# A change to a kernel

A Trainium2 kernel in raw Bass. Each change is traced through the code before it is run; then its result is given, and at the end why.

## The inputs

From the reference program:

~~~python
kernel_name = 'mk_vit_tower_postln_d2_tok_img256_r4_d77a67'
~~~

The reference program's inputs, by name, type and shape:

~~~text
x: float32 [8, 1, 1024, 64]
L0_tok_d_gamma_batched: float32 [1024, 1024]
L0_tok_Wq: float32 [64, 64]
L0_tok_bq: float32 [64]
L0_tok_Wk: float32 [64, 64]
L0_tok_bk: float32 [64]
L0_tok_Wv: float32 [64, 64]
L0_tok_bv: float32 [64]
L0_tok_Wo: float32 [64, 64]
L0_tok_bo: float32 [64]
L0_tok_prelu_a: float32 []
L0_attn_in_proj_w: float32 [256, 64]
L0_attn_conv_w: float32 [128, 1, 4]
L0_attn_conv_b: float32 [128]
L0_attn_sel_w: float32 [48, 128]
L0_attn_dt_w: float32 [128, 16]
L0_attn_dt_b: float32 [128]
L0_attn_A: float32 [128, 16]
L0_attn_D_param: float32 [128]
L0_attn_out_w: float32 [64, 128]
L0_ffn_gate_w: float32 [64, 16]
L0_ffn_gate_b: float32 [16]
L0_ffn_w1: float32 [16, 64, 128]
L0_ffn_w2: float32 [16, 64, 128]
L0_ffn_w3: float32 [16, 128, 64]
L1_attn_w_qkv: float32 [192, 64]
L1_attn_w_proj: float32 [64, 64]
L1_attn_b_proj: float32 [64]
L1_attn_rel_bias: float32 [127]
L1_ffn_route_id: int32 [64]
L1_ffn_Wi: float32 [128, 64]
L1_ffn_bi: float32 [128]
L1_ffn_Wr: float32 [2, 16, 128, 128]
L1_ffn_br: float32 [2, 16, 128]
L1_ffn_Ws: float32 [2, 1, 128, 128]
L1_ffn_bs: float32 [2, 1, 128]
L1_ffn_Wo: float32 [64, 128]
L1_ffn_bo: float32 [64]
~~~

## The kernel

This version passes the check below. Parts that the changes do not touch are left out, as marked.

~~~python
from contextlib import ExitStack
import numpy as np
import concourse.bass as bass
from concourse import mybir
F32 = mybir.dt.float32
BF16 = mybir.dt.bfloat16
I32 = mybir.dt.int32
ALU = mybir.AluOpType
ACT = mybir.ActivationFunctionType
AX = mybir.AxisListType
P = 128
B, T, D = 8, 1024, 64
PAIRS = B // 2
NT = T // P
CH = 512
NC = T // CH
NCH = 256
NN = T // NCH
E = 128
NS = 16
NX = 16
HID = 128
WS, H, HD = 64, 8, 8
NW = T // WS
LAYERS = 2
EPS = 1e-5
SUM_STEPS = 6
WCOL = HID + 1
# ... lines 29 to 37 stand in the diff
    gated=4 * NX, summed=4 * (NX - 1),
    q_zero=2, aq_ps=NC, ak_ps=NC, av_ps=2, q_blocks=2 * NC, k_blocks=H, k_blocks_late=H, v_blocks=4, att_ps=NW, biased=NW, row_max=NW,
    shifted=NW, att_exp=NW, probT_ps=NW, probT_sb=NW, pv_ps=NW, normed=NW, outT_ps=NW // 2, outT_sb=NW // 2,
    proj_ps=NW // 2,
    f_in_ps=2, f0_ready=2, l0_ps=2, l1_ps=2, l0_first=1, l0_second=1, l1_first=1, l1_second=1,
    r_ready=3 * NC, squared=4 * NN, var_ps=4 * NN, rstd=4 * NN, h_ready=4 * NN,
)
def build_tower(nc, i, out):
    with ExitStack() as ctx:
        def sb(name, shape, dt=F32):
            return ctx.enter_context(nc.sbuf_tensor(name, shape, dt))
        sem = {n: ctx.enter_context(nc.semaphore(n)) for n in PER}
        loaded = ctx.enter_context(nc.semaphore("loaded"))
        zeroed = ctx.enter_context(nc.semaphore("zeroed"))
        fold_ps = ctx.enter_context(nc.semaphore("fold_ps"))
        fold_sb = ctx.enter_context(nc.semaphore("fold_sb"))
        mix_loaded = ctx.enter_context(nc.semaphore("mix_loaded"))
        decay_loaded = [ctx.enter_context(nc.semaphore(f"decay_loaded{s}")) for s in range(NT)]
        table_loaded = ctx.enter_context(nc.semaphore("table_loaded"))
# ... lines 57 to 62 stand in the diff
        dve_chain = ctx.enter_context(nc.semaphore("dve_chain"))
        act_chain = ctx.enter_context(nc.semaphore("act_chain"))
        pair_done = ctx.enter_context(nc.semaphore("pair_done"))
        decayT = sb("decayT", [P, NT, T])
        wq_bd = sb("wq_bd", [P, P])
        wk_bd = sb("wk_bd", [P, P])
        wvo_bd = sb("wvo_bd", [P, P])
        wvT = sb("wvT", [D, D])
# ... lines 71 to 77 stand in the diff
        w_dt = sb("w_dt", [P, E])
        gate_bd = sb("gate_bd", [P, 2 * NX])
        w_a = sb("w_a", [P, 2, NX, HID], BF16)
        w_b = sb("w_b", [P, 2, NX, HID], BF16)
        w_c = [sb(f"w_c{g}", [P, 2, NX, HID], BF16) for g in range(2)]
        to_model = sb("to_model", [P, NX + 4, D])
        w3 = to_model[:, 0:NX]
        foT, out_wT = to_model[:, NX], to_model[:, NX + 1]
        projT = to_model[:, NX + 2:NX + 4]
# ... lines 87 to 91 left out
        table_dram = nc.dram_tensor("routed_table", (P, LAYERS, NX, WCOL), F32, kind="Internal").ap()
        consts = sb("consts", [P, i["consts"].shape[1]])
        pick = sb("pick", [P, 2 * NS], BF16)
        route = sb("route", [1, B * NT], I32)
        ident = consts[:, 0:P]
        centre = consts[:, P:2 * P]
        average = consts[:, 2 * P:3 * P]
        head_mask = consts[:, 3 * P:3 * P + H]
        order = consts[:, 3 * P + H:3 * P + H + NX]
        VEC = {n: k for k, n in enumerate(i["vec_names"])}
# ... lines 102 to 110 stand in the diff
        h = [even, odd, even, odd, even]
# ... lines 112 to 118 stand in the diff
        dt = steps[:, 0:2 * T].rearrange("p (g t) -> p g t", g=2)
        u = steps[:, 2 * T:4 * T].rearrange("p (g t) -> p g t", g=2)
# ... lines 121 to 130 stand in the diff
        x_b = xc[:, 1, :].bitcast(BF16).rearrange("p (g t) -> p g t", g=2)
        x_part = zs[:, 0, :].bitcast(BF16).rearrange("p (k t) -> p k t", k=2)
        x_left = zs[:, 1, :]
        logits, logits2, hit, pick1, pick2, gates = [
            scratch[:, 8 + k // 4, (k % 4) * 256:(k % 4 + 1) * 256].rearrange("p (g e) -> p g e", e=NX)
# ... lines 136 to 146 left out
        ps = ctx.enter_context(nc.psum_tensor("ps", [P, 8, CH], F32))
        def banks(k, n=2):
            return ps[:, k:k + n, :].rearrange("p a b -> p (a b)")
# ... lines 150 to 158 left out
        def att_out(m):
            return xc[:, 1, (m % 2) * P:(m % 2 + 1) * P]
        def att_outT(m):
            return zs[:, 1, (m % 2) * P:(m % 2 + 1) * P]
        kb = scratch[:, 0:8].rearrange("p a (w h k) -> p (a w) h k", w=2, h=H)
        def dA_slot(k):
            return scratch[:, k % 2]
        def dbu_slot(k):
            return scratch[:, 2 + k % 2]
        def c_slot(k):
            return scratch[:, 4 + k % 2]
        def hs_slot(k):
# ... lines 171 to 176 stand in the diff
            return scratch[:, 2 * l + g]
        RES_BANK = (0, 0, 6, 4)
        VAR_BANKS = ((2, 3, 4, 5), (2, 3, 4, 5), (0, 1, 2, 3), (6, 7, 2, 3))
        def norm_chunk(bank, c):
            return banks(bank)[:, c * NCH:(c + 1) * NCH]
        def res_bias(k):
            return (None, None, out_bias[:, 0:1], out_bias[:, 1:2])[k]
        R_COUNT = (0, NC, 2 * NC, 2 * NC)
        def at(pair, name, n):
            return pair * PER[name] + n
# ... lines 187 to 191 left out
        def _(sp):
            sp.wait_ge(zeroed, 1)
            for dst, src in [(wq_bd[0:D, 0:D], i["wq"]), (wq_bd[D:P, D:P], i["wq"]),
                             (wk_bd[0:D, 0:D], i["wk"]), (wk_bd[D:P, D:P], i["wk"]),
                             (vec[:, :], i["vec"]), (rows[:, :], i["rows"]),
                             (wvT[:, :], i["wvT"]), (wo_tok[:, :], i["wo_tok"]),
                             (sel_dt[:, :], i["sel_dt"]), (dt_wT[:, :], i["dt_wT"]), (consts[:, :], i["consts"])]:
                sp.dma_start(dst, src).then_inc(mix_loaded, 16)
            sp.dma_start(xT[:, :], i["x_first"]).then_inc(sem["x_loaded"], 16)
# ... lines 201 to 207 stand in the diff
                (aq_bd[0:D, 0:D], i["aqT"]), (aq_bd[D:P, D:P], i["aqT"]),
                (ak_bd[0:D, 0:D], i["akT"]), (ak_bd[D:P, D:P], i["akT"]),
                (av_bd[0:D, 0:D], i["avT"]), (av_bd[D:P, D:P], i["avT"]),
# ... lines 211 to 214 left out
            sp.dma_start(table_dram, table).then_inc(sem["stored"], 16)
            def move(pair, more):
                sp.wait_ge(sem["h_ready"], at(pair, "h_ready", NN))
                sp.wait_ge(sem["stored"], 16)
                if more:
                    sp.dma_start(xT[:, :], i["x_next"][:, bass.ts(pair, T)]).then_inc(sem["x_loaded"], 16)
# ... lines 221 to 228 left out
                sp.dma_start(out[:, bass.ts(pair, T)], h[4][:, :]).then_inc(sem["stored"], 16)
# ... lines 230 to 232 left out
            sp.wait_ge(sem["stored"], 16 * (PAIRS + 1))
        @block.gpsimd
        def _(pool):
            pool.memset(wq_bd[:, :], 0.0)
            pool.memset(wk_bd[:, :], 0.0)
            pool.memset(gate_bd[:, :], 0.0)
            pool.memset(aq_bd[:, :], 0.0)
# ... lines 240 to 250 stand in the diff
                pool.tensor_tensor(wsT[:, l, :], wsT[:, l, :], ident, ALU.add).then_inc(shared_ready, 1)
            pool.wait_ge(mix_loaded, 16 * MIX_LOADS)
            pool.wait_ge(shared_ready, LAYERS)
            for l in range(LAYERS):
                t = table[:, l, :, 0:HID]
                pool.tensor_tensor(t, t, wsT[:, l, :].unsqueeze(1).to_broadcast([P, NX, HID]), ALU.add)
# ... lines 257 to 262 stand in the diff
            for k in range(1, SUM_STEPS):
                half //= 2
                pool.wait_ge(out_centred, k)
                pool.tensor_tensor(out_sum[:, :, 0:half], out_sum[:, :, 0:half], out_sum[:, :, half:2 * half],
                                   ALU.add).then_inc(out_centred, 1)
            pool.wait_ge(out_centred, SUM_STEPS)
            pool.tensor_scalar(out_sum[:, :, 0], out_sum[:, :, 0], 1.0 / D, 1.0, ALU.mult, ALU.mult)\
                .then_inc(out_centred, 1)
            pool.wait_ge(out_centred, SUM_STEPS + 1)
            pool.tensor_tensor(to_model[:, :, :], to_model[:, :, :],
                               out_sum[:, :, 0:1].to_broadcast([P, NX + 4, D]),
                               ALU.subtract).then_inc(out_centred, 1)
            pool.wait_ge(table_ready, LAYERS)
            pool.wait_ge(w12_loaded, 16 * 4)
            for m in range(2):
                w = w12[m].rearrange("p a b -> p (a b)").rearrange("p (e c) -> p e c", e=NX)
                left = scratch[:, 10:12].rearrange("p a b -> p (a b)").rearrange("p (e c) -> p e c", e=NX)
                pool.tensor_scalar(w_a[:, m], w, 1.0, 1.0, ALU.mult, ALU.mult).then_inc(w12_split, 1)
                pool.wait_ge(w12_split, 5 * m + 1)
                pool.tensor_tensor(left, w, w_a[:, m], ALU.subtract).then_inc(w12_split, 1)
                pool.wait_ge(w12_split, 5 * m + 2)
                pool.tensor_scalar(w_b[:, m], left, 1.0, 1.0, ALU.mult, ALU.mult).then_inc(w12_split, 1)
                pool.wait_ge(w12_split, 5 * m + 3)
                pool.tensor_tensor(w_c[0][0:D, m], left[0:D], w_b[0:D, m], ALU.subtract)
                pool.tensor_scalar(w_c[1][0:D, m], w_a[0:D, m], 1.0, 1.0, ALU.mult, ALU.mult).then_inc(w12_split, 1)
                pool.wait_ge(w12_split, 5 * m + 4)
                pool.tensor_tensor(w_c[1][D:P, m], left[D:P], w_b[D:P, m], ALU.subtract)
# ... lines 290 to 295 stand in the diff
                        pool.wait_ge(sem["scanned"], at(pair, "scanned", k + 1))
                        pool.wait_ge(sem["c_sb"], at(pair, "c_sb", k + 1))
                        if k >= 3:
                            pool.wait_ge(sem["y_summed"], at(pair, "y_summed", k - 2))
                        pool.tensor_tensor(hc_slot(k), hs_slot(k), c_slot(k),
                                           ALU.mult).then_inc(sem["hc_ready"], 1)
                own, other = slice(D, P), slice(0, D)
                pool.wait_ge(sem["x_low"], at(pair, "x_low", NN))
                pool.tensor_tensor(x_b[other, 1, :], x_left[own], x_part[own, 1, :],
                                   ALU.subtract)
                pool.tensor_scalar(x_a[own, 1, :], x_part[own, 0, :], 1.0, 1.0, ALU.mult, ALU.mult)
# ... lines 307 to 309 left out
                for k in range(4, 4 * NX):
# ... lines 311 to 315 left out
                    pool.tensor_tensor(a, a, gated_out(k), ALU.add).then_inc(sem["summed"], 1)
                for w in range(NW):
# ... lines 318 to 320 left out
                    pool.tensor_tensor(
# ... lines 322 to 324 left out
                        ALU.subtract).then_inc(sem["shifted"], 1)
        @block.tensor
        def _(pe):
# ... lines 328 to 332 left out
            pe.matmul(ps[:, 2, 0:E], sel_dt[:, :], dt_wT[:, :], start=True, stop=True).then_inc(fold_ps, 1)
            pe.wait_ge(fold_sb, 1)
            with pe.Fori(0, PAIRS) as pair:
                mm = pe.matmul
# ... lines 337 to 342 left out
                for c in range(NC):
                    mm(ps[:, c, :], wq_bd[:, :], xT[:, c * CH:(c + 1) * CH], start=True, stop=True)\
                        .then_inc(sem["q_ps"], 1)
                pe.wait_ge(pair_done, pair + 1)
                for c in range(NC):
                    mm(ps[:, 2 + c, :], wk_bd[:, :], xT[:, c * CH:(c + 1) * CH], start=True, stop=True)\
                        .then_inc(sem["k_ps"], 1)
                for t in range(NT):
                    m = mm(ps[:, 6 + t // 4, (t % 4) * P:(t % 4 + 1) * P], xT[:, t * P:(t + 1) * P], wvo_bd[:, :],
                           start=True, stop=True)
                    if t % 4 == 3:
                        m.then_inc(sem["vw_ps"], 1)
                def scores(k):
                    g, s = divmod(k, NT)
                    half = slice(D * g, D * g + D)
                    pe.wait_ge(sem["qk_sb"], at(pair, "qk_sb", 2 * NC))
                    if k >= 2:
                        pe.wait_ge(sem["masked"], at(pair, "masked", k - 1))
                    for c in range(NC):
                        m = mm(ps[:, 2 * (k % 2) + c, :], qk[half, 1, s * P:(s + 1) * P],
                               qk[half, 0, c * CH:(c + 1) * CH], start=True, stop=True)
                    m.then_inc(sem["scores"], 1)
# ... lines 365 to 415 stand in the diff
                        m = mm(ps[:, 2 * (k % 2) + c, :], pick[:, n:n + 1].to_broadcast([P, P]),
                               bc[:, g, c * CH:(c + 1) * CH], start=True, stop=True)
# ... lines 418 to 423 stand in the diff
                        m = mm(ps[:, 4 + c, :], pick[:, NS + n:NS + n + 1].to_broadcast([P, P]),
                               bc[:, g, c * CH:(c + 1) * CH], start=True, stop=True)
                    m.then_inc(sem["c_ps"], 1)
                def sum_states(k):
# ... lines 428 to 434 stand in the diff
                        m = mm(ps[:, 6 + c, :], ident, hc_slot(k)[:, c * CH:(c + 1) * CH],
                               start=(n == 0), stop=(n == NS - 1))
                    m.then_inc(sem["y_summed"], 1)
                LAG = 2
                spread_b(0)
                for k in range(2 * NS + LAG):
                    if k + 1 < 2 * NS:
                        spread_b(k + 1)
                    if k < 2 * NS:
                        spread_c(k)
                    if k == 2 * NS + LAG - 1:
                        pe.wait_ge(sem["dbu_ready"], at(pair, "dbu_ready", 2 * NS))
# ... lines 447 to 464 left out
                def hidden(k):
# ... lines 466 to 471 left out
                    cols = slice(c * CH, (c + 1) * CH)
# ... lines 473 to 477 left out
                pe.wait_ge(w12_split, 10)
# ... lines 479 to 493 left out
                pe.wait_ge(sem["summed"], at(pair, "summed", 4 * (NX - 1)))
                for t in range(NT):
                    m = mm(ps[:, t // 4, (t % 4) * P:(t % 4 + 1) * P],
                           acc[:, t, :, :].rearrange("p a b -> p (a b)"), ident, start=False, stop=True,
                           skip_group_check=True)
# ... lines 499 to 517 left out
                def att_scores(w):
                    c = w // (NW // NC)
                    pe.wait_ge(sem["q_blocks"], at(pair, "q_blocks", 2 * NC if w else 2))
# ... lines 521 to 546 left out
                def att_out_turn(m_):
                    pe.wait_ge(sem["normed"], at(pair, "normed", 2 * m_ + 2))
                    pe.transpose(ps[:, 4 + m_ % 2, 3 * P:4 * P], att_out(m_), ident).then_inc(sem["outT_ps"], 1)
                def att_proj(m_):
                    pe.wait_ge(sem["outT_sb"], at(pair, "outT_sb", m_ + 1))
                    for ww in range(2):
                        col = (2 * m_ + ww) * WS
                        for g in range(2):
                            m = mm(ps[D * g:D * g + D, 6 + col // CH, col % CH:col % CH + WS], projT[:, ww, :],
                                   att_outT(m_)[:, g * WS:(g + 1) * WS], start=False, stop=True,
                                   skip_group_check=True)
# ... lines 558 to 599 left out
        def _(act):
# ... lines 601 to 612 left out
            act.activation(w_dt[:, :], ps[:, 2, 0:E], ACT.Copy).then_inc(fold_sb, 1)
            with act.Fori(0, PAIRS) as pair:
                count[0] = 0
                def then(ins):
                    link(act, act_chain, per, pair, count, ins)
                def norm(k):
                    for c in range(NN):
# ... lines 620 to 622 left out
                        act.activation(sq[:, c * NCH:(c + 1) * NCH], norm_chunk(RES_BANK[k], c), ACT.Square,
                                       bias=res_bias(k) if k >= 2 else 0.0).then_inc(sem["squared"], 1)
                    for c in range(NN):
                        cols = slice(c * NCH, (c + 1) * NCH)
                        act.wait_ge(sem["var_ps"], at(pair, "var_ps", NN * k + c + 1))
                        then(act.activation(rs[:, cols], ps[:, VAR_BANKS[k][c], 0:NCH], ACT.Ln, bias=v("eps")))
                        act.activation(rs[:, cols], rs[:, cols], ACT.Exp, scale=-0.5).then_inc(sem["rstd"], 1)
                for c in range(NC):
                    act.wait_ge(sem["q_ps"], at(pair, "q_ps", c + 1))
                    act.activation(qk[:, 0, c * CH:(c + 1) * CH], ps[:, c, :], ACT.Identity, bias=v("bq"))\
                       .then_inc(sem["qk_sb"], 1)
                for c in range(NC):
# ... lines 635 to 666 stand in the diff
                        act.wait_ge(sem["hc_ready"], at(pair, "hc_ready", k - 1))
                    act.activation(c_slot(k), banks(4), ACT.Copy).then_inc(sem["c_sb"], 1)
                norm(0)
                act.wait_ge(sem["top_diff"], at(pair, "top_diff", 1))
                act.activation(g2[:, :], g2[:, :], ACT.Exp).then_inc(sem["top_exp"], 1)
                for k in range(4 * NX):
# ... lines 673 to 675 left out
                    act.activation(scratch[:, k % 2, 0:CH], ps[:, k % 2, :], ACT.Silu).then_inc(sem["silu_ready"], 1)
# ... lines 677 to 679 left out
                for hh in range(H):
                    act.activation(kb[:, 0:NW // 2, hh, :], ps[:, 2, :].rearrange("p (a b) -> p a b", b=WS), ACT.Copy,
                                   scale=head_mask[:, hh:hh + 1]).then_inc(sem["k_blocks"], 1)
                for c in range(NC):
                    act.wait_ge(sem["aq_ps"], at(pair, "aq_ps", c + 1))
                    for g in range(2):
                        half = slice(D * g, D * g + D)
                        act.activation(qb[half, NW // 2 * c:NW // 2 * (c + 1), D * g:D * g + WS],
                                       ps[half, c, :].rearrange("p (a b) -> p a b", b=WS), ACT.Copy,
                                       scale=float(HD) ** -0.5).then_inc(sem["q_blocks"], 1)
                for s in range(NW + 4):
                    if s < NW:
# ... lines 692 to 694 left out
                        act.activation(att_prob(s), att_shift(s), ACT.Exp).then_inc(sem["att_exp"], 1)
                    if 0 <= s - 1 < NW:
# ... lines 697 to 700 left out
                        act.activation(att_probT(w), ps[:, 2 + w % 2, :], ACT.Copy).then_inc(sem["probT_sb"], 1)
# ... lines 702 to 709 left out
                for g in range(2):
                    act.wait_ge(sem["f_in_ps"], at(pair, "f_in_ps", g + 1))
                    act.activation(ffn_in(0, g), banks(2 * g), ACT.Relu, bias=v("bi")).then_inc(sem["f0_ready"], 1)
# ... lines 713 to 722 left out
        def _(dve):
            dve.wait_ge(padded, 1)
# ... lines 725 to 728 left out
            with dve.Fori(0, PAIRS) as pair:
                count, per = [0], DVE_CHAIN
                def then(ins):
                    link(dve, dve_chain, per, pair, count, ins)
                def norm(k):
                    for c in range(NN):
                        cols = slice(c * NCH, (c + 1) * NCH)
                        r = norm_chunk(RES_BANK[k], c)
                        dve.wait_ge(sem["rstd"], at(pair, "rstd", NN * k + c + 1))
                        if k >= 2:
                            dve.scalar_tensor_tensor(out=h[k + 1][:, cols], in0=r, scalar=res_bias(k), in1=rs[:, cols],
                                                     op0=ALU.add, op1=ALU.mult).then_inc(sem["h_ready"], 1)
                        else:
                            dve.tensor_tensor(h[k + 1][:, cols], r, rs[:, cols], ALU.mult)\
                               .then_inc(sem["h_ready"], 1)
                        if k == 0:
                            dve.wait_ge(sem["h_ready"], at(pair, "h_ready", c + 1))
                            then(dve.tensor_copy(x_part[:, 0, cols], h[1][:, cols]))
                            then(dve.tensor_tensor(x_left[:, cols], h[1][:, cols], x_part[:, 0, cols], ALU.subtract))
                            dve.tensor_copy(x_part[:, 1, cols], x_left[:, cols]).then_inc(sem["x_low"], 1)
                for c in range(2):
                    dve.wait_ge(sem["vw_ps"], at(pair, "vw_ps", c + 1))
# ... lines 751 to 808 stand in the diff
                for k in range(2 * NS):
                    g, n = divmod(k, NS)
                    if k + 1 < 2 * NS:
# ... lines 812 to 815 left out
                        dve.wait_ge(sem["hc_ready"], at(pair, "hc_ready", k - 2))
                    dve.tensor_tensor_scan(hs_slot(k), dA_slot(k), dbu_slot(k), 0.0,
                                           ALU.mult, ALU.add).then_inc(sem["scanned"], 1)
# ... lines 819 to 828 stand in the diff
                dve.tensor_copy(x_a[0:D, 0, :], x_part[0:D, 0, :])
                dve.tensor_copy(x_b[0:D, 0, :], x_part[0:D, 0, :])
                dve.tensor_copy(x_a[D:P, 0, :], x_part[0:D, 1, :])
                dve.tensor_tensor(x_b[D:P, 0, :], x_left[0:D], x_part[0:D, 1, :], ALU.subtract)\
# ... lines 833 to 835 left out
                def wide(t):
                    return t[:, :].unsqueeze(2).to_broadcast([P, G, NX])
                order_b = order.unsqueeze(1).to_broadcast([P, G, NX])
# ... lines 839 to 862 left out
                def gate(k):
# ... lines 864 to 868 left out
                    dve.tensor_tensor(gated_out(k) if e else acc[:, 4 * c:4 * c + 4, g, :],
                                      ps[:, 4 + k % 2, 0:4 * D].rearrange("p (a b) -> p a b", a=4),
                                      gates_v[:, 4 * c:4 * c + 4, g, e:e + 1].to_broadcast([P, 4, D]),
                                      ALU.mult).then_inc(sem["gated"], 1)
                for k in range(4 * NX):
# ... lines 874 to 876 left out
                    dve.tensor_tensor(scratch[:, 3 + k % 3, 0:CH], scratch[:, k % 2, 0:CH], ps[:, 2 + k % 2, :],
                                      ALU.mult).then_inc(sem["hidden"], 1)
# ... lines 879 to 881 left out
                for g in range(2):
                    dve.wait_ge(sem["gated"], at(pair, "gated", 4 * NX))
# ... lines 884 to 886 left out
                for hh in range(H):
                    dve.tensor_scalar(kb[:, NW // 2:NW, hh, :], ps[:, 3, :].rearrange("p (a b) -> p a b", b=WS),
                                      head_mask[:, hh:hh + 1], None, ALU.mult).then_inc(sem["k_blocks_late"], 1)
                dve.wait_ge(sem["av_ps"], at(pair, "av_ps", 2))
                av = banks(4).rearrange("p (w g hp d) -> p w g hp d", w=NW, g=2, hp=H // 2)
                for a in range(2):
                    half = slice(D * a, D * a + D)
                    for g in range(2):
                        dve.tensor_copy(vb[half, :, :, g, a, 0:HD], av[half, :, g, :, :]).then_inc(sem["v_blocks"], 1)
                def att_norm(m_):
# ... lines 897 to 900 left out
                    for g in range(2):
                        half = slice(D * g, D * g + D)
# ... lines 903 to 905 left out
                    for g in range(2):
                        half = slice(D * g, D * g + D)
# ... lines 908 to 925 left out
                for l in range(LAYERS):
                    dve.wait_ge(sem["l0_ps" if l == 0 else "l1_ps"], at(pair, "l0_ps" if l == 0 else "l1_ps", 2))
                    for t in range(NT):
                        m = dve.tensor_scalar(ffn_in(l + 1, 1)[:, t * P:(t + 1) * P],
                                              ps[:, (6 if l == 0 else 2) + t // 4, (t % 4) * P:(t % 4 + 1) * P],
                                              w_ring[:, l, 1, t, HID:HID + 1], 0.0, ALU.add, ALU.max)
                    m.then_inc(sem["l0_second" if l == 0 else "l1_second"], 1)
                norm(3)
# ... lines 934 to 942 stand in the diff
    import concourse.bacc as _bacc
    from concourse import mybir as _mybir
    from concourse.bass_utils import run_bass_kernel_spmd as _run
    a = {k: _np.asarray(x) for k, x in a.items()}
    f32 = _np.float32
    def col(x):
        x = x.reshape(-1)
# ... lines 950 to 956 stand in the diff
    )
    names, columns = [], []
    for n, x in vecs.items():
        names += [n] + [f"{n}_{k}" for k in range(1, x.shape[1])]
# ... lines 961 to 967 stand in the diff
    head = (part[:, None] % D // HD == _np.arange(H)[None, :]).astype(f32)
    consts = _np.concatenate([
        _np.eye(P, dtype=f32), _np.eye(P, dtype=f32) - same / D, same / D, head,
        _np.broadcast_to(NX - _np.arange(NX, dtype=f32), (P, NX))], axis=1)
# ... lines 972 to 977 stand in the diff
    br = a["L1_ffn_br"].transpose(2, 0, 1)[..., None]
    xT = a["x"].reshape(2, PAIRS, T, D).transpose(0, 3, 1, 2).reshape(P, PAIRS * T)
    arrays = dict(
        x_first=xT[:, 0:T], x_next=xT[:, T:],
# ... lines 982 to 988 stand in the diff
        aqT=qkv[0:D].T, akT=qkv[D:2 * D].T, avT=qkv[2 * D:3 * D].T, projT=a["L1_attn_w_proj"].T,
        fiT=a["L1_ffn_Wi"].T, foT=a["L1_ffn_Wo"].T, wsT=a["L1_ffn_Ws"].reshape(LAYERS, HID, HID).transpose(2, 0, 1),
        table=_np.concatenate([wr, br], axis=3), route=a["L1_ffn_route_id"].reshape(2, PAIRS, NT)
        .transpose(1, 0, 2).reshape(1, B * NT),
# ... lines 993 to 995 left out
    for name, x in arrays.items():
        x = _np.ascontiguousarray(x)
        maps[f"in_{name}"] = x
        ins[name] = nc.dram_tensor(f"in_{name}", x.shape, _mybir.dt.from_np(x.dtype), kind="ExternalInput").ap()
# ... lines 1000 to 1005 left out
~~~

## The check

Each version is built for the chip and then run in the instruction-level simulator with its race detector on. The run must end, and the outputs must be finite and agree with the reference within bounds. A version can fail by a data race, a semaphore race, a deadlock, NaN or inf, wrong values, a read of memory that it has not written, or a refusal by the build. The simulator fills memory that was never written with NaN and refuses most reads of bytes that still belong to an earlier tile. The race detector takes semaphore waits and drains, with what follows from them, as order. Queue order serves between TensorE's matmuls and transposes, except in the row-tile case below; on another engine it does not order a compute instruction's write after an earlier compute instruction's read, whatever the distance. It also counts as data races, when nothing orders them, two engines on one PSUM bank and 32-partition quadrant, reads included; two matmuls from different row tiles of one tiling mode into one bank and quadrant; and two Pool instructions in which different Q7 cores both read or both write the same 16 partitions, the cores being counted from each operand's start partition. A wait on an engine's compute instruction covers its earlier compute instructions. Most reads of SBUF or PSUM bytes last written under another tensor's name are refused, padding included.

## Change 1, to the kernel above

~~~diff
--- before.py
+++ after.py
@@ -29,9 +29,9 @@
 PER = dict(
     x_loaded=16, w_routed=16 * LAYERS * 2 * NT, stored=16,
     q_ps=NC, k_ps=NC, vw_ps=2, qk_sb=2 * NC, vw_sb=2, scores=2 * NT, masked=2 * NT, retained=2 * NT,
-    y_ready=2, yT_ps=2, h0_ready=2,
-    xin_ps=2, xin_sb=2, z_ps=2, z_ready=2, conv_ready=2, xc_ready=2, sel_ps=2, dt_ps=2, sel_hi=2, sel_split=2,
-    dt_neg=2, dt_ln=2, dt_ready=2, u_ready=2,
+    y_pos=2 * NC, y_neg=2 * NC, h0_ready=2 * NC, taps_ready=4,
+    xin_ps=2, z_ps=2, z_ready=2, xc_ready=2, sel_ps=2, dt_ps=2, sel_hi=2, sel_split=2,
+    dt_read=2, dt_ln=2, dt_ready=1, dt_late=1, u_ready=1, u_late=1,
     b_ps=2 * NS, c_ps=2 * NS, dA_ready=2 * NS, c_sb=2 * NS, dbu_ready=2 * NS, scanned=2 * NS, hc_ready=2 * NS,
     y_summed=2 * NS, y_read=2, gated_y=2,
     logit_ps=1, x_low=NN, x_split=1, x_split_g1=1, top_diff=1, top_exp=1, hh_ps=4 * NX, silu_ready=4 * NX, hidden=4 * NX, expert_ps=4 * NX,
@@ -57,6 +57,7 @@
         w12_loaded = ctx.enter_context(nc.semaphore("w12_loaded"))
         w12_split = ctx.enter_context(nc.semaphore("w12_split"))
         padded = ctx.enter_context(nc.semaphore("padded"))
+        conv_folded = ctx.enter_context(nc.semaphore("conv_folded"))
         out_centred = ctx.enter_context(nc.semaphore("out_centred"))
         shared_ready = ctx.enter_context(nc.semaphore("shared_ready"))
         table_ready = ctx.enter_context(nc.semaphore("table_ready"))
@@ -71,7 +72,8 @@
         wo_tok = sb("wo_tok", [D, D])
         vec = sb("vec", [P, i["vec"].shape[1]])
         rows = sb("rows", [P, i["rows"].shape[1]])
-        in_proj = sb("in_proj", [P, 2, 2 * E])
+        in_z = sb("in_z", [P, 2, E])
+        in_x = sb("in_x", [P, 2, 2, E])
         selT = sb("selT", [P, P])
         sel_dt = sb("sel_dt", [NS, E])
         dt_wT = sb("dt_wT", [NS, E])
@@ -102,9 +104,8 @@
         def v(name, k=0):
             return vec[:, VEC[name] + k:VEC[name] + k + 1]
         vo_row = sb("vo_row", [P, P])
-        bo_row = rows[:, 0:D]
-        gate_row = rows[:, D:D + NX]
-        rel_row = rows[:, D + NX:D + NX + WS]
+        gate_row = rows[:, 0:NX]
+        rel_row = rows[:, NX:NX + WS]
         bc = sb("bc", [P, 2, T], BF16)
         xT = bc[:, :, :].bitcast(F32).rearrange("p a b -> p (a b)")
         even, odd = sb("h_even", [P, T]), sb("h_odd", [P, T])
@@ -112,7 +113,7 @@
         work = sb("work", [P, 4 * T + 32])
         sq, rs = [work[:, k * T:(k + 1) * T] for k in (1, 2)]
         y_tok = work[:, 3 * T:4 * T].rearrange("p (t g d) -> p t g d", t=NT, g=2)
-        xpad = sb("xpad", [P, 2, T + 3])
+        taps = sb("taps", [P, 2, T + 3])
         xc = sb("xc", [P, 2, T])
         zs = sb("zs", [P, 2, T])
         steps = sb("steps", [P, LAYERS * 2 * NT * WCOL])
@@ -121,10 +122,11 @@
         scratch = sb("scratch", [P, 12, T])
         qk = dt
         vw = xc[:, 0, :].rearrange("p (a b) -> p a b", a=NT)
-        y_neg = zs[:, 0, :].rearrange("p (t g d) -> p t g d", t=NT, g=2)
+        y_pos, y_neg = zs[:, 0, :], zs[:, 1, :]
         w_ring = steps[:, :].rearrange("p (l g t c) -> p l g t c", l=LAYERS, g=2, t=NT)
         table = work[:, 0:LAYERS * NX * WCOL].rearrange("p (l e c) -> p l e c", l=LAYERS, e=NX)
         wsT = scratch[:, 6, 0:LAYERS * HID].rearrange("p (l c) -> p l c", l=LAYERS)
+        in_src = scratch[:, 10, 0:E]
         out_sum = scratch[:, 7, 0:(NX + 4) * D // 2].rearrange("p (a b) -> p a b", a=NX + 4)
         w12 = [u, scratch[:, 8:10]]
         x_a = xc[:, 0, :].bitcast(BF16).rearrange("p (g t) -> p g t", g=2)
@@ -171,6 +173,10 @@
             return scratch[:, 6 + k % 3]
         def hc_slot(k):
             return scratch[:, 9 + k % 3]
+        def dt_pos(g):
+            return scratch[:, (4, 11)[g]]
+        def dt_neg(g):
+            return scratch[:, (2, 10)[g]]
         def gated_out(k):
             return scratch[:, 6 + k % 2, 0:4 * D].rearrange("p (a b) -> p a b", a=4)
         def ffn_in(l, g):
@@ -201,7 +207,7 @@
             for s in range(NT):
                 sp.dma_start(decayT[:, s, :], i["decayT"][:, s, :]).then_inc(decay_loaded[s], 16)
             for dst, src in [
-                (in_proj[0:D, 0, :], i["in_projT"]), (in_proj[D:P, 1, :], i["in_projT"]), (selT[:, :], i["selT"]),
+                (in_src[0:D, :], i["in_xT"]), (in_src[D:P, :], i["in_xT"]), (in_x[:, :, :, :], i["taps"]), (in_z[0:D, 0, :], i["in_zT"]), (in_z[D:P, 1, :], i["in_zT"]), (selT[:, :], i["selT"]),
                 (pick[:, :], i["pick"]), (out_wT, i["out_wT"]), (w3, i["w3"]),
                 (foT, i["foT"]), (fiT[0:D, 0, :], i["fiT"]), (fiT[D:P, 1, :], i["fiT"]),
                 (gate_bd[0:D, 0:NX], i["gate_w"]), (gate_bd[D:P, NX:2 * NX], i["gate_w"]),
@@ -240,11 +246,11 @@
             pool.memset(ak_bd[:, :], 0.0)
             pool.memset(av_bd[:, :], 0.0)
             pool.memset(projT, 0.0)
-            pool.memset(in_proj[:, :, :], 0.0)
+            pool.memset(in_z[:, :, :], 0.0)
             pool.memset(fiT[:, :, :], 0.0)
             pool.memset(wvo_bd[:, :], 0.0).then_inc(zeroed, 1)
             pool.memset(vb[:, :, :, :, :, :], 0.0)
-            pool.memset(xpad[:, :, :], 0.0).then_inc(padded, 1)
+            pool.memset(taps[:, :, :], 0.0).then_inc(padded, 1)
             pool.wait_ge(table_loaded, 16 * 2)
             pool.wait_ge(mix_loaded, 16 * MIX_LOADS)
             for l in range(LAYERS):
@@ -257,6 +263,9 @@
                 t = table[:, l, :, HID]
                 pool.tensor_scalar(t, t, v("bs", l), None, ALU.add).then_inc(table_ready, 1)
             pool.wait_ge(loaded, 16 * LOADS)
+            pool.tensor_tensor(in_x[:, :, :, :].rearrange("p a b e -> p (a b) e"),
+                               in_x[:, :, :, :].rearrange("p a b e -> p (a b) e"),
+                               in_src[:, :].unsqueeze(1).to_broadcast([P, 4, E]), ALU.mult).then_inc(conv_folded, 1)
             half = D // 2
             pool.tensor_tensor(out_sum, to_model[:, :, 0:half], to_model[:, :, half:D],
                                ALU.add).then_inc(out_centred, 1)
@@ -290,6 +299,11 @@
                 pool.tensor_scalar(w_c[0][D:P, m], w_a[D:P, m], 1.0, 1.0, ALU.mult, ALU.mult).then_inc(w12_split, 1)
                 pool.wait_ge(w12_split, 5 * m + 5)
             with pool.Fori(0, PAIRS) as pair:
+                pool.wait_ge(sem["dt_ln"], at(pair, "dt_ln", 2))
+                pool.tensor_tensor(dt[:, 1, :], dt_pos(1), dt_neg(1), ALU.add).then_inc(sem["dt_late"], 1)
+                pool.wait_ge(sem["dt_late"], at(pair, "dt_late", 1))
+                pool.wait_ge(w12_split, 10)
+                pool.tensor_tensor(u[:, 1, :], dt[:, 1, :], xc[:, 1, :], ALU.mult).then_inc(sem["u_late"], 1)
                 for g in range(2):
                     for n in range(NS):
                         k = g * NS + n
@@ -365,51 +379,46 @@
                 scores(0)
                 for k in range(2 * NT):
                     g, s = divmod(k, NT)
+                    half = slice(D * g, D * g + D)
                     if k + 1 < 2 * NT:
                         scores(k + 1)
                     pe.wait_ge(sem["masked"], at(pair, "masked", k + 1))
                     pe.wait_ge(sem["vw_sb"], at(pair, "vw_sb", 2))
-                    for t in range(NT):
-                        m = mm(ps[:, 4 + g, t * D:(t + 1) * D], scratch[:, k % 4, t * P:(t + 1) * P],
-                               vw[:, s, D * g:D * g + D], start=(s == 0 and t == 0), stop=(s == NT - 1),
-                               skip_group_check=True)
-                    m.then_inc(sem["retained"], 1)
-                for t in range(NT):
-                    pe.wait_ge(sem["y_ready"], at(pair, "y_ready", 2))
-                    m = pe.transpose(ps[:, 6 + t // 4, (t % 4) * P:(t % 4 + 1) * P],
-                                     y_tok[:, t, :, :].rearrange("p a b -> p (a b)"), ident)
-                    if t % 4 == 3:
-                        m.then_inc(sem["yT_ps"], 1)
+                    for c in range(NC):
+                        m = mm(ps[half, 4 + c, :], vw[:, s, half], scratch[:, k % 4, c * CH:(c + 1) * CH],
+                               start=(s == 0), stop=(s == NT - 1))
+                        m.then_inc(sem["retained"], 1)
                 pe.wait_ge(loaded, 16 * LOADS)
-                for g in range(2):
-                    pe.wait_ge(sem["h0_ready"], at(pair, "h0_ready", 2))
-                    if g:
-                        pe.wait_ge(sem["xin_sb"], at(pair, "xin_sb", 1))
-                    for c in range(NC):
-                        m = mm(ps[:, c, :], in_proj[:, g, 0:E], h[0][:, c * CH:(c + 1) * CH], start=True, stop=True)
+                pe.wait_ge(conv_folded, 1)
+                for g in range(2):
+                    pe.wait_ge(sem["taps_ready"], at(pair, "taps_ready", 2 * g + 2))
+                    for c in range(NC):
+                        for lag in range(2):
+                            m = mm(ps[:, 2 * g + c, :], in_x[:, g, lag, :],
+                                   taps[:, g, c * CH + 3 - 2 * lag:c * CH + 3 - 2 * lag + CH],
+                                   start=(lag == 0), stop=(lag == 1))
                     m.then_inc(sem["xin_ps"], 1)
-                    if g:
-                        pe.wait_ge(sem["z_ready"], at(pair, "z_ready", 1))
-                    for c in range(NC):
-                        m = mm(ps[:, 2 + c, :], in_proj[:, g, E:2 * E], h[0][:, c * CH:(c + 1) * CH],
+                for g in range(2):
+                    pe.wait_ge(sem["h0_ready"], at(pair, "h0_ready", 2 * NC))
+                    for c in range(NC):
+                        m = mm(ps[:, 4 + 2 * g + c, :], in_z[:, g, :], h[0][:, c * CH:(c + 1) * CH],
                                start=True, stop=True)
                     m.then_inc(sem["z_ps"], 1)
                 for g in range(2):
-                    pe.wait_ge(sem["xc_ready"], at(pair, "xc_ready", g + 1))
+                    pe.wait_ge(sem["xc_ready"], at(pair, "xc_ready", 2))
                     if g:
-                        pe.wait_ge(sem["sel_split"], at(pair, "sel_split", 1))
-                    for c in range(NC):
-                        m = mm(ps[:, 4 + c, :], selT[:, :], xc[:, g, c * CH:(c + 1) * CH], start=True, stop=True)
+                        pe.wait_ge(sem["z_ready"], at(pair, "z_ready", 2))
+                    for c in range(NC):
+                        m = mm(ps[:, 4 * g + c, :], selT[:, :], xc[:, g, c * CH:(c + 1) * CH], start=True, stop=True)
                     m.then_inc(sem["sel_ps"], 1)
-                    if g:
-                        pe.wait_ge(sem["dt_neg"], at(pair, "dt_neg", 1))
-                    for c in range(NC):
-                        m = mm(ps[:, 6 + c, :], w_dt[:, :], xc[:, g, c * CH:(c + 1) * CH], start=True, stop=True)
+                    for c in range(NC):
+                        m = mm(ps[:, 4 * g + 2 + c, :], w_dt[:, :], xc[:, g, c * CH:(c + 1) * CH],
+                               start=True, stop=True)
                     m.then_inc(sem["dt_ps"], 1)
                 def spread_b(k):
                     g, n = divmod(k, NS)
-                    pe.wait_ge(sem["sel_split"], at(pair, "sel_split", 2))
-                    pe.wait_ge(sem["z_ready"], at(pair, "z_ready", 2))
+                    pe.wait_ge(sem["sel_split"], at(pair, "sel_split", 1 + g))
+                    pe.wait_ge(sem["dt_read"], at(pair, "dt_read", 1))
                     if k >= 2:
                         pe.wait_ge(sem["dbu_ready"], at(pair, "dbu_ready", k - 1))
                     for c in range(NC):
@@ -418,6 +427,8 @@
                     m.then_inc(sem["b_ps"], 1)
                 def spread_c(k):
                     g, n = divmod(k, NS)
+                    if k == 0:
+                        pe.wait_ge(sem["sel_split"], at(pair, "sel_split", 2))
                     if k:
                         pe.wait_ge(sem["c_sb"], at(pair, "c_sb", k))
                     for c in range(NC):
@@ -428,7 +439,7 @@
                     g, n = divmod(k, NS)
                     pe.wait_ge(sem["hc_ready"], at(pair, "hc_ready", k + 1))
                     if n == 0:
-                        pe.wait_ge(sem["dt_neg"], at(pair, "dt_neg", 2))
+                        pe.wait_ge(sem["dt_read"], at(pair, "dt_read", 2))
                         if g:
                             pe.wait_ge(sem["y_read"], at(pair, "y_read", 1))
                     for c in range(NC):
@@ -635,32 +646,36 @@
                     act.wait_ge(sem["k_ps"], at(pair, "k_ps", c + 1))
                     act.activation(qk[:, 1, c * CH:(c + 1) * CH], ps[:, 2 + c, :], ACT.Identity, bias=v("bk"))\
                        .then_inc(sem["qk_sb"], 1)
-                for c in range(NC):
-                    act.wait_ge(sem["yT_ps"], at(pair, "yT_ps", c + 1))
-                    act.wait_ge(sem["stored"], at(pair, "stored", 16))
-                    act.activation(h[0][:, c * CH:(c + 1) * CH], ps[:, 6 + c, :], ACT.Copy)\
-                       .then_inc(sem["h0_ready"], 1)
+                for g in range(2):
+                    half = slice(D * g, D * g + D)
+                    for c in range(NC):
+                        act.wait_ge(sem["retained"], at(pair, "retained", NC * ((g + 1) * NT - 1) + c + 1))
+                        act.activation(y_pos[half, c * CH:(c + 1) * CH], ps[half, 4 + c, :], ACT.Relu,
+                                       bias=v("bo_tok")[half]).then_inc(sem["y_pos"], 1)
                 for g in range(2):
                     act.wait_ge(sem["xin_ps"], at(pair, "xin_ps", g + 1))
-                    act.activation(xpad[:, g, 3:3 + T], banks(0), ACT.Copy).then_inc(sem["xin_sb"], 1)
+                    act.activation(xc[:, g, :], banks(2 * g), ACT.Silu, bias=v("conv_b")).then_inc(sem["xc_ready"], 1)
+                for g in range(2):
                     act.wait_ge(sem["z_ps"], at(pair, "z_ps", g + 1))
-                    act.activation(zs[:, g, :], banks(2), ACT.Silu).then_inc(sem["z_ready"], 1)
-                for g in range(2):
-                    act.wait_ge(sem["conv_ready"], at(pair, "conv_ready", g + 1))
-                    act.activation(xc[:, g, :], scratch[:, g], ACT.Silu, bias=v("conv_b")).then_inc(sem["xc_ready"], 1)
+                    act.activation(zs[:, g, :], banks(4 + 2 * g), ACT.Silu).then_inc(sem["z_ready"], 1)
+                act.preload_act_table_set("natural_log_exp_and_others")
                 for g in range(2):
                     act.wait_ge(sem["sel_ps"], at(pair, "sel_ps", g + 1))
-                    act.activation(bc[:, g, :], banks(4), ACT.Copy).then_inc(sem["sel_hi"], 1)
-                act.preload_act_table_set("natural_log_exp_and_others")
-                for g in range(2):
-                    act.wait_ge(sem["dt_neg"], at(pair, "dt_neg", g + 1))
-                    then(act.activation(scratch[:, 2 + g], scratch[:, 2 + g], ACT.Exp))
-                    act.activation(scratch[:, 2 + g], scratch[:, 2 + g], ACT.Ln, bias=v("one")).then_inc(sem["dt_ln"], 1)
-                act.wait_ge(sem["u_ready"], at(pair, "u_ready", 2))
+                    act.activation(bc[:, g, :], banks(4 * g), ACT.Copy).then_inc(sem["sel_hi"], 1)
+                    act.wait_ge(sem["dt_ps"], at(pair, "dt_ps", g + 1))
+                    act.activation(dt_pos(g), banks(4 * g + 2), ACT.Relu, bias=v("dt_b"))
+                    m = act.activation(dt_neg(g), banks(4 * g + 2), ACT.Abs, bias=v("dt_b"))
+                    m.then_inc(sem["dt_read"], 1)
+                    act.wait_ge(sem["dt_read"], at(pair, "dt_read", g + 1))
+                    then(act.activation(dt_neg(g), dt_neg(g), ACT.Exp, scale=-1.0))
+                    act.activation(dt_neg(g), dt_neg(g), ACT.Ln, bias=v("one")).then_inc(sem["dt_ln"], 1)
+                act.wait_ge(sem["u_ready"], at(pair, "u_ready", 1))
                 for k in range(2 * NS):
                     g, n = divmod(k, NS)
                     if k >= 2:
                         act.wait_ge(sem["scanned"], at(pair, "scanned", k - 1))
+                    if k == NS:
+                        act.wait_ge(sem["dt_late"], at(pair, "dt_late", 1))
                     act.activation(dA_slot(k), dt[:, g, :], ACT.Exp, scale=v("A", n)).then_inc(sem["dA_ready"], 1)
                     act.wait_ge(sem["c_ps"], at(pair, "c_ps", k + 1))
                     if k >= 2:
@@ -751,58 +766,54 @@
                     dve.tensor_tensor(vw[:, 4 * c:4 * c + 4, :], ps[:, 6 + c, :].rearrange("p (a b) -> p a b", a=4),
                                       vo_row[:, :].unsqueeze(1).to_broadcast([P, 4, P]), ALU.add)\
                        .then_inc(sem["vw_sb"], 1)
+                def shrink(g):
+                    half = slice(D * g, D * g + D)
+                    for c in range(NC):
+                        cols = slice(c * CH, (c + 1) * CH)
+                        dve.wait_ge(sem["y_pos"], at(pair, "y_pos", NC * g + c + 1))
+                        dve.tensor_scalar(y_neg[half, cols], ps[half, 4 + c, :], v("bo_tok")[half], 0.0,
+                                          ALU.add, ALU.min).then_inc(sem["y_neg"], 1)
+                        dve.wait_ge(sem["y_neg"], at(pair, "y_neg", NC * g + c + 1))
+                        if g == 0 and c == 0:
+                            dve.wait_ge(sem["stored"], at(pair, "stored", 16))
+                        dve.scalar_tensor_tensor(out=h[0][half, cols], in0=y_neg[half, cols], scalar=v("prelu")[half],
+                                                 in1=y_pos[half, cols], op0=ALU.mult, op1=ALU.add)\
+                           .then_inc(sem["h0_ready"], 1)
                 for k in range(2 * NT):
                     dve.wait_ge(decay_loaded[k % NT], 16)
                     dve.wait_ge(sem["scores"], at(pair, "scores", k + 1))
+                    if k == NT + 2:
+                        shrink(0)
                     if k >= 4:
-                        dve.wait_ge(sem["retained"], at(pair, "retained", k - 3))
+                        dve.wait_ge(sem["retained"], at(pair, "retained", NC * (k - 3)))
                     dve.tensor_tensor(scratch[:, k % 4], banks(2 * (k % 2)), decayT[:, k % NT, :], ALU.mult)\
                        .then_inc(sem["masked"], 1)
-                dve.wait_ge(sem["stored"], 16)
-                for g in range(2):
-                    dve.wait_ge(sem["retained"], at(pair, "retained", (g + 1) * NT))
-                    y = y_tok[:, :, g, :]
-                    yn = y_neg[:, :, g, :]
-                    then(dve.tensor_tensor(y, ps[:, 4 + g, :].rearrange("p (a b) -> p a b", a=NT),
-                                           bo_row.unsqueeze(1).to_broadcast([P, NT, D]), ALU.add))
-                    then(dve.tensor_scalar(yn, y, 0.0, v("prelu"), ALU.min, ALU.mult))
-                    dve.scalar_tensor_tensor(out=y, in0=y, scalar=0.0, in1=yn, op0=ALU.max, op1=ALU.add)\
-                       .then_inc(sem["y_ready"], 1)
-                for g in range(2):
-                    dve.wait_ge(sem["xin_sb"], at(pair, "xin_sb", g + 1))
-                    cv = scratch[:, g]
-                    then(dve.tensor_scalar(cv, xpad[:, g, 0:T], v("conv_w", 0), None, ALU.mult))
-                    for k in range(1, 4):
-                        m = dve.scalar_tensor_tensor(out=cv, in0=xpad[:, g, k:k + T], scalar=v("conv_w", k), in1=cv,
-                                                     op0=ALU.mult, op1=ALU.add)
-                        if k < 3:
-                            then(m)
-                    m.then_inc(sem["conv_ready"], 1)
+                shrink(1)
+                for g in range(2):
+                    own, other = slice(D * g, D * g + D), slice(D * (1 - g), D * (1 - g) + D)
+                    dve.wait_ge(sem["h0_ready"], at(pair, "h0_ready", NC * (g + 1)))
+                    dve.tensor_copy(taps[own, g, 3:3 + T], h[0][own, :]).then_inc(sem["taps_ready"], 1)
+                    dve.tensor_copy(taps[other, g, 4:3 + T], h[0][own, 0:T - 1]).then_inc(sem["taps_ready"], 1)
                 for g in range(2):
                     dve.wait_ge(out_centred, SUM_STEPS + 2)
                     dve.wait_ge(sem["sel_hi"], at(pair, "sel_hi", g + 1))
                     left = scratch[:, 6 + g]
-                    then(dve.tensor_tensor(left[D:P], banks(4)[D:P], bc[D:P, g, :], ALU.subtract))
+                    then(dve.tensor_tensor(left[D:P], banks(4 * g)[D:P], bc[D:P, g, :], ALU.subtract))
                     then(dve.tensor_copy(bc[D:P, g, :], left[D:P]))
                     dve.tensor_tensor(bc[96:P, g, :], left[96:P], bc[96:P, g, :], ALU.subtract)\
                        .then_inc(sem["sel_split"], 1)
-                    dve.wait_ge(sem["dt_ps"], at(pair, "dt_ps", g + 1))
-                    arg = scratch[:, 4 + g]
-                    then(dve.tensor_scalar(arg, banks(6), v("dt_b"), None, ALU.add))
-                    dve.scalar_tensor_tensor(out=scratch[:, 2 + g], in0=arg, scalar=-1.0, in1=arg,
-                                             op0=ALU.mult, op1=ALU.min).then_inc(sem["dt_neg"], 1)
-                for g in range(2):
-                    dve.wait_ge(sem["dt_ln"], at(pair, "dt_ln", g + 1))
-                    dve.scalar_tensor_tensor(out=dt[:, g, :], in0=scratch[:, 4 + g], scalar=0.0, in1=scratch[:, 2 + g],
-                                             op0=ALU.max, op1=ALU.add).then_inc(sem["dt_ready"], 1)
-                    dve.wait_ge(sem["dt_ready"], at(pair, "dt_ready", g + 1))
-                    dve.wait_ge(w12_split, 10)
-                    dve.tensor_tensor(u[:, g, :], dt[:, g, :], xc[:, g, :], ALU.mult).then_inc(sem["u_ready"], 1)
-                dve.wait_ge(sem["u_ready"], at(pair, "u_ready", 2))
+                dve.wait_ge(sem["dt_ln"], at(pair, "dt_ln", 1))
+                dve.tensor_tensor(dt[:, 0, :], dt_pos(0), dt_neg(0), ALU.add).then_inc(sem["dt_ready"], 1)
+                dve.wait_ge(sem["dt_ready"], at(pair, "dt_ready", 1))
+                dve.wait_ge(w12_split, 10)
+                dve.tensor_tensor(u[:, 0, :], dt[:, 0, :], xc[:, 0, :], ALU.mult).then_inc(sem["u_ready"], 1)
+                dve.wait_ge(sem["u_ready"], at(pair, "u_ready", 1))
                 def drive(k):
                     dve.wait_ge(sem["b_ps"], at(pair, "b_ps", k + 1))
                     if k >= 2:
                         dve.wait_ge(sem["scanned"], at(pair, "scanned", k - 1))
+                    if k == NS:
+                        dve.wait_ge(sem["u_late"], at(pair, "u_late", 1))
                     dve.tensor_tensor(dbu_slot(k), u[:, k // NS, :], banks(2 * (k % 2)), ALU.mult)\
                        .then_inc(sem["dbu_ready"], 1)
                 drive(0)
@@ -819,10 +830,10 @@
                     if k in (NS + 1, 2 * NS - 1):
                         gg = k // (2 * NS - 1)
                         dve.wait_ge(sem["y_summed"], at(pair, "y_summed", (gg + 1) * NS))
-                        dve.scalar_tensor_tensor(out=xpad[:, gg, 3:3 + T], in0=xc[:, gg, :], scalar=v("D"),
+                        dve.scalar_tensor_tensor(out=u[:, gg, :], in0=xc[:, gg, :], scalar=v("D"),
                                                  in1=banks(6), op0=ALU.mult, op1=ALU.add).then_inc(sem["y_read"], 1)
                         dve.wait_ge(sem["y_read"], at(pair, "y_read", gg + 1))
-                        dve.tensor_tensor(u[:, gg, :], xpad[:, gg, 3:3 + T], zs[:, gg, :], ALU.mult)\
+                        dve.tensor_tensor(u[:, gg, :], u[:, gg, :], zs[:, gg, :], ALU.mult)\
                            .then_inc(sem["gated_y"], 1)
                 norm(0)
                 dve.wait_ge(sem["x_low"], at(pair, "x_low", NN))
@@ -934,9 +945,9 @@
                 dve.memset(m1[:, :], 0.0).then_inc(pair_done, 1)
                 assert count[0] == per, count[0]
 MIX_LOADS = 11
-LOADS = 20
+LOADS = 23
 ACT_CHAIN = 18
-DVE_CHAIN = 51
+DVE_CHAIN = 39
 def kernel(**a):
     import ml_dtypes
     import numpy as _np
@@ -950,7 +961,7 @@
         return _np.concatenate([x] * (P // x.size)).reshape(P, 1)
     vecs = dict(
         bq=col(a["L0_tok_bq"]), bk=col(a["L0_tok_bk"]), bv=col(a["L0_tok_bv"]),
-        prelu=_np.broadcast_to(a["L0_tok_prelu_a"], (P, 1)), conv_w=a["L0_attn_conv_w"].reshape(E, 4),
+        prelu=_np.broadcast_to(a["L0_tok_prelu_a"], (P, 1)), bo_tok=col(a["L0_tok_bo"]),
         conv_b=col(a["L0_attn_conv_b"]), dt_b=col(a["L0_attn_dt_b"]), A=a["L0_attn_A"], D=col(a["L0_attn_D_param"]),
         b_proj=col(a["L1_attn_b_proj"]), bo=col(a["L1_ffn_bo"]), bi=col(a["L1_ffn_bi"]),
         bs=a["L1_ffn_bs"].reshape(LAYERS, HID).T, eps=_np.full((P, 1), EPS, f32), one=_np.ones((P, 1), f32),
@@ -961,7 +972,7 @@
         columns.append(x)
     windows = _np.lib.stride_tricks.sliding_window_view(a["L1_attn_rel_bias"], WS)[::-1]
     rows = _np.concatenate([
-        _np.broadcast_to(a["L0_tok_bo"], (P, D)), _np.broadcast_to(a["L0_ffn_gate_b"], (P, NX)),
+        _np.broadcast_to(a["L0_ffn_gate_b"], (P, NX)),
         _np.concatenate([windows, windows])], axis=1)
     part = _np.arange(P)
     same = (part[:, None] // D == part[None, :] // D).astype(f32)
@@ -972,6 +983,13 @@
     pick = _np.zeros((P, 2 * NS), ml_dtypes.bfloat16)
     for q in (0, 2, 3):
         pick[32 * q + _np.arange(2 * NS), _np.arange(2 * NS)] = 1
+    in_projT = a["L0_attn_in_proj_w"].T
+    conv_w = a["L0_attn_conv_w"].reshape(E, 4)
+    taps = _np.empty((P, 2, 2, E), f32)
+    for g in range(2):
+        for lag in range(2):
+            taps[D * g:D * g + D, g, lag] = conv_w[:, 3 - 2 * lag]
+            taps[D * (1 - g):D * (1 - g) + D, g, lag] = conv_w[:, 2 - 2 * lag]
     sel = a["L0_attn_sel_w"]
     qkv = a["L1_attn_w_qkv"]
     wr = a["L1_ffn_Wr"].transpose(3, 0, 1, 2)
@@ -982,7 +1000,8 @@
         decayT=a["L0_tok_d_gamma_batched"].T.reshape(NT, P, T).transpose(1, 0, 2),
         wq=a["L0_tok_Wq"], wk=a["L0_tok_Wk"], wvT=a["L0_tok_Wv"].T, wo_tok=a["L0_tok_Wo"],
         vec=_np.concatenate(columns, axis=1), rows=rows, consts=consts, pick=pick,
-        in_projT=a["L0_attn_in_proj_w"].T, selT=_np.concatenate([sel[NS:]] * 4).T, sel_dt=sel[:NS],
+        taps=taps, in_xT=in_projT[:, 0:E],
+        in_zT=in_projT[:, E:], selT=_np.concatenate([sel[NS:]] * 4).T, sel_dt=sel[:NS],
         dt_wT=a["L0_attn_dt_w"].T, out_wT=a["L0_attn_out_w"].T, gate_w=a["L0_ffn_gate_w"],
         w1=a["L0_ffn_w1"].transpose(1, 0, 2).reshape(D, 2, T), w2=a["L0_ffn_w2"].transpose(1, 0, 2).reshape(D, 2, T),
         w3=a["L0_ffn_w3"].transpose(1, 0, 2),
~~~

### Trace

**Step 1. The diff, hunk by hunk.**
- PER: drops `y_ready`, `yT_ps`, `xin_sb`, `conv_ready`, `dt_neg`. Adds `y_pos`, `y_neg`, `taps_ready`, `dt_read`, `dt_late`, `u_late`. `h0_ready` becomes 2*NC, `dt_ready` and `u_ready` become 1. The line with `retained=2 * NT` is context.
- New semaphore `conv_folded`. `in_proj` becomes `in_z` [P,2,E] and `in_x` [P,2,2,E]. `xpad` becomes `taps`. `rows` loses D columns. `y_pos`, `y_neg` sit on `zs`. `in_src` sits on `scratch[:,10]`.
- `dt_pos` is scratch 4 and 11; `dt_neg` is scratch 2 and 10.
- SP loads five tensors where there were two.
- Pool: memsets of `in_z` and `taps`, the fold into `in_x`, and per pair `dt[:,1]` and `u[:,1]`.
- PE: retention now writes `ps[half, 4 + c, :]`; `xin` on banks 0-3, `z` on 4-7, sel on 4g, dt on 4g+2.
- ACT: Relu into `y_pos`, SiLU straight from PSUM, softplus as Relu plus Ln(1+Exp(-Abs)).
- DVE: `shrink`, tap copies, half of the dt/u work; the conv is removed.
- Constants LOADS 23, DVE_CHAIN 39; host arrays follow.

**Step 2. Constants.** The old list had two `in_proj` loads; the new one has two `in_src`, one `in_x` and two `in_z`, so 20 + 3 = 23 agrees. Removed `then(...)` calls on DVE: 4 in the prelu block, 3 per g in the conv (6), 1 per g for `arg` (2), so 51 − 12 = 39 agrees. ACT keeps its one `then` per g in softplus, so 18 stands. SBUF grows by about 1 KiB per partition.

**Step 3. Convolution algebra.** For g the own half holds h[t] at column 3+t. The other half is written at `4:3 + T` from `0:T - 1`, so column 3+t holds h[t−1] and column 3 stays zero from the memset. Lag 0 starts at column 3 and uses `conv_w[:, 3]` and `conv_w[:, 2]`; lag 1 starts at column 1, giving h[t−2] and h[t−3] with `conv_w[:, 1]` and `conv_w[:, 0]`. The four taps are right. `pe.wait_ge(conv_folded, 1)` precedes the first use of `in_x`.

**Step 4. Retention in pair 0.** `m.then_inc(sem["retained"], 1)` stands inside `for c in range(NC)`, so each k gives 2 increments. ACT waits for `NC * ((g + 1) * NT - 1) + c + 1`: 15, 16 for g=0 and 31, 32 for g=1. k=7 delivers exactly 15 and 16; k=15 delivers 31 and 32. DVE waits `NC * (k - 3)`: at k=4 that is 2, the end of k=0, whose slot is reused. Pair 0 counts match. While ACT reads partitions 0-63 of bank 4, PE writes partitions 64-127 for g=1; these are different quadrants, which the Trainium skill's PSUM page says may be accessed together.

**Step 5. Does pair 0 lock up at `shrink(0)`?** It runs at k=10 and needs `y_pos` 1 and 2, hence retained 15 and 16, hence masked 8. DVE has issued masked up to 10 by then. It proceeds. The `stored` wait is 16 in pair 0, from the table store.

**Step 6. `retained` in pair 1.** `at(pair, name, n)` is `pair * PER[name] + n`, and PER gives `retained=2 * NT` = 16. The increments per pair are 2*NT*NC = 32. Is the entry enlarged elsewhere? The hunk prints the whole group of lines 29-37 and changes the neighbour line only; the remaining printed entries do not name `retained`. `at` is absolute and every semaphore counts on across pairs, as the `pair * PER` base implies. So at the start of pair 1 the count is already 32, while the waits take base 16.
- ACT, g=0: waits for 16+15 = 31 and 16+16 = 32. Both are met before any retention matmul of pair 1.
- ACT, g=1: waits for 47 and 48; the true end is 63 and 64. The values 47 and 48 come at k=7, when g=1 has not begun.
- DVE at k=4: waits for 18, already met; k=11: 16+16 = 32, still met with no retention done.

**Step 7. What follows on the memory.** In pair 1 ACT issues its q and k copies, then reads `ps[0:64, 4, :]` at once. PE's writes to that bank and those quadrants wait for `masked` and `vw_sb`, which DVE raises; `scores` waits for `qk_sb`, which covers only ACT's earlier copies. Nothing puts the Relu before or after the matmul with `start=(s == 0)`. A read by ACT and a write by TensorE on one bank and quadrant are then unordered. Similarly DVE rewrites `scratch[:, k % 4]` at k=4 while PE may still read slot 0 for k=0. `scores` of k=4 waits for `masked` only, and the retention of k=0 follows `scores(1)` on PE. Scores(4) is issued after retention of k=2, so a wait on `scores` 5 does cover retention 0 through PE's earlier instructions. That second suspicion closes; the ACT read does not.

**Step 8. Scratch 10 and 11 in pair 0.** Pool's prologue uses `left = scratch[:, 10:12]` until the w12 split ends. ACT now writes `dt_pos(1)` in 11 and `dt_neg(1)` in 10 after waiting for `dt_ps`. Is that behind `w12_split`? PE's path to `dt_ps` waits for `xc_ready`, `z_ready`, `conv_folded` and `loaded`; `conv_folded` is raised before the split. DVE waits for `w12_split` only after `dt_ln`. No printed line orders ACT's write after Pool's use of `left`; ACT's prologue lines are left out, so this is a second probable race and not a closed one. The old code had only Pool in these slots at that point.

**Step 9. Remaining places.** The fold reads `in_src` in scratch 10 before `left` overwrites it; Pool's `out_centred` waits on later instructions cover that read. `u[:, 1]` is written by Pool after `w12_split` 10 and read by DVE at k=NS after `u_late`. `dt[:, 1]` is read by ACT after `dt_late`. The new operands are legal: Pool touches only SBUF, and each DVE op has at most one PSUM tensor.

**Step 10. Weighing.** Pair 0 may already fail on scratch 10-11. Pair 1 fails on any schedule, because the `retained` base is 16 short of the real count and ACT's read of bank 4 has no order against PE's writes. Both are data races, and stale values would only come after them. No build fault or hang shows earlier. The forecast is a data race.

Verdict before the run: it fails with a data race (chance of passing: 3 in 100).

### Result

The version failed with a data race.

~~~text
RaceCondition: Single-core race (core 0)
WRITE(scratch) without proper synchronization with prior op READ(scratch) which is Pool instruction #42, but this WRITE is only synchronized with Pool instructions through #24.
Prior Instruction I-884 :  PL TensorScalarPtr wait:S[w12_split]>=7 out=[dt.bfloat16@w_b_set+2048:[[4096, 128], [1, 2048]]] in=[dt.float32@scratch_set+10240:[[12288, 128], [1, 2048]], 1, 1] op0=AluOpType.mult reverse0=False op1=AluOpType.mult reverse1=False apply_transpose=False is_tensor_scalar_addr=False is_scalar_tensor_tensor=False is_tensor_tensor_scan=False negate_second_output=False  update:S[w12_split]++1
Current Instruction I-3799 : ACT Activation wait:S[dt_ps]>=R[Activation_tmp_3748] out=[dt.float32@scratch_set+11264:[[12288, 128], [1, 1024]]] in=[dt.float32@ps_set+3072:[[4096, 128], [1, 1024]], dt.float32@vec_set+6:[[31, 128], [1, 1]], 1, 0] func=ActivationFunctionType.Relu 
~~~

## Trying a fix

Step 8 found this: I-3799 is Relu into `dt_pos(1)` (11264), I-884 Pool's read of `left` at `w12_split>=7`; 42 exceeds the covered 24. ACT must wait for count 10, before its first write there. Step 6's `retained` base is mended too: 2 * NT * NC.

~~~diff
--- before.py
+++ after.py
@@ -29,5 +29,5 @@
 PER = dict(
     x_loaded=16, w_routed=16 * LAYERS * 2 * NT, stored=16,
-    q_ps=NC, k_ps=NC, vw_ps=2, qk_sb=2 * NC, vw_sb=2, scores=2 * NT, masked=2 * NT, retained=2 * NT,
+    q_ps=NC, k_ps=NC, vw_ps=2, qk_sb=2 * NC, vw_sb=2, scores=2 * NT, masked=2 * NT, retained=2 * NT * NC,
     y_pos=2 * NC, y_neg=2 * NC, h0_ready=2 * NC, taps_ready=4,
     xin_ps=2, z_ps=2, z_ready=2, xc_ready=2, sel_ps=2, dt_ps=2, sel_hi=2, sel_split=2,
@@ -664,4 +664,6 @@
                     act.activation(bc[:, g, :], banks(4 * g), ACT.Copy).then_inc(sem["sel_hi"], 1)
                     act.wait_ge(sem["dt_ps"], at(pair, "dt_ps", g + 1))
+                    if g:
+                        act.wait_ge(w12_split, 10)
                     act.activation(dt_pos(g), banks(4 * g + 2), ACT.Relu, bias=v("dt_b"))
                     m = act.activation(dt_neg(g), banks(4 * g + 2), ACT.Abs, bias=v("dt_b"))
~~~

Count 10 stands on the last Pool instruction of the split, so it covers every use of `left` before ACT writes scratch 10 and 11. The split waits on no printed result of the pair loop, so a deadlock is unlikely. With 32 as base, ACT and DVE wait for the current pair's matmuls; the within-pair counts stay. The main risk is a further race in left-out lines that reuse `zs` or scratch across pairs, which the first fault hid. Chance of passing: 80 in 100.

The patched version passed the check.

The run confirms that both edits together pass in the simulator; the patched version was not run on a chip. The wait on `w12_split` cures the reported race and gives up only the overlap of the g = 1 softplus with Pool's split in pair 0. No run tested the `retained` hunk alone, so its need rests on the recount of 32 increments per pair. The printed lines show no other place to mend.

## Why change 1 failed

The deciding rule is the check's: semaphore waits and drains, with what follows from them, give order between engines. A wait for an early prologue step, such as `conv_folded`, says nothing of a later one. In the first passing kernel softplus used slots 2 to 5, and slots 10 and 11 next went to Pool's own `hc_slot`, behind its waits. The Trainium skill's overview calls unsynchronised access to one memory a real hazard, so a chip whose ACT arrives early would corrupt the split weights; that timing is not run.

The trace in hindsight. The forecast was right. Step 8 found the reported race, and the run settles its doubt over ACT's left-out prologue: nothing there gave the order. Step 10 leaned instead on `retained`. The recount upholds that second fault, though no run shows it by itself; the patched version has it repaired. Step 7's "waits for `masked` only" is false: `scores` also waits for `qk_sb`; the closure stands. Step 6's "changes the neighbour line only" is false: the hunk replaces the three lines below the `retained` line; that line itself is unchanged, so the step's count stands. Step 2's "about 1 KiB" recounts as 1024 − 256 − 12 = 756 bytes from the printed shapes.

To carry over. When a change moves a loop's temporaries into scratch that another engine's prologue uses, find a wait on the new writer's path that covers the last prologue access, not merely an earlier prologue step. When an increment moves into an inner loop, recount its per-iteration base too.
